# A change to a kernel

A Trainium2 kernel in raw Bass. Each change is traced through the code before it is run; then its result is given, and at the end why.

## The kernel

This version passes the check below. Parts that the changes do not touch are left out, as marked.

~~~python
from contextlib import ExitStack
import concourse.bass as bass
from concourse import mybir
ALU = mybir.AluOpType
ACT = mybir.ActivationFunctionType
AX_X = mybir.AxisListType.X
F32 = mybir.dt.float32
F32R = mybir.dt.float32r
P = 128
EPS = 1e-5
def gated_attention_and_experts(nc, x, ctx_in, g_xattn, g_ffn, ln1_g, ln1_b, ln2_g, ln2_b,
                                wq, wk, wv, wfc, wg, ws1, ws3, ws2, we1, we3, we2, out):
    B, L, D = x.shape
    E, _, F = we1.shape
    HEADS = 16
    HD = D // HEADS
    SCALE = float(HD) ** -0.5
    NT = B * L // P
    HG = HEADS // 2
    CG = HG * HD
    NE = E + 1
    FH = F // P
    CH = 4
    NC = NT // CH
    CT = CH * P
    UP = 2 * F
    WUP = NE * UP
    WALL = WUP + NE * FH * D
    WSL = WALL // NT
    VW = 2 * HD + 2
    NHP = HEADS // 2
# ... lines 32 to 35 left out
    with ExitStack() as stack:
        def sb(name, shape, dt=F32):
            return stack.enter_context(nc.sbuf_tensor(name, shape, dt))
        def sem(name):
            return stack.enter_context(nc.semaphore(name))
        x_sb = sb("x_sb", [P, NT, D])
        c_sb = sb("c_sb", [P, NT, D])
        w_raw = sb("w_raw", [P, WALL])
        w_hi = sb("w_hi", [P, WALL], F32R)
        w_lo = sb("w_lo", [P, WALL], F32R)
        xT_hi = sb("xT_hi", [P, NC, CT], F32R)
        xT_lo = sb("xT_lo", [P, NC, CT], F32R)
# ... lines 48 to 50 left out
        wfc_sb = sb("wfc_sb", [P, D])
# ... lines 52 to 58 left out
        ident = sb("ident", [P, P])
# ... lines 60 to 62 left out
        mv = sb("mv", [P, 2, 2, 2])
        var_eps = sb("var_eps", [P, 2])
        var_x = sb("var_x", [P, 1])
        var_x_eps = sb("var_x_eps", [P, 1])
        rstd_x = sb("rstd_x", [P, 1])
        scale_in = sb("scale_in", [P, 2, 2])
        var2_eps = sb("var2_eps", [P, 1])
        minus_half = sb("minus_half", [P, 2])
        eps = sb("eps", [P, 2])
        norm = sb("norm", [P, 2, 2, D])
# ... lines 73 to 76 left out
        q_blk = sb("q_blk", [P, 2, 2, P])
        v_mov = sb("v_mov", [P, 2, NHP, 2, VW])
        row_max = sb("row_max", [P, 2, HEADS])
        prob = sb("prob", [P, 2, HEADS, L])
        probT = sb("probT", [P, 2, NHP, P])
        inv_sum = sb("inv_sum", [P, NHP, 2])
        attn = sb("attn", [P, 2, D])
        attnT = sb("attnT", [P, 2, D])
        stats2 = sb("stats2", [P, 6])
        mv2 = sb("mv2", [P, 2, 2])
        rs2 = sb("rs2", [P, 2])
        xn2 = sb("xn2", [P, 2, D])
        gt = sb("gt", [P, NT, E])
        gt2 = sb("gt2", [P, NT, E])
        pick1 = sb("pick1", [P, NT, E])
        pick2 = sb("pick2", [P, NT, E])
        key = sb("key", [P, NT, E])
# ... lines 94 to 101 left out
        h_hi = sb("h_hi", [P, 2, FH, CT], F32R)
        h_lo = sb("h_lo", [P, 2, FH, CT], F32R)
        ps = stack.enter_context(nc.psum_tensor("ps", [P, 8, 512], F32))
        p_in = ps[:, 0, 0:2 * D].rearrange("p (a d) -> p a d", a=2)
        p_kq = ps[:, 1, 0:4 * L].rearrange("p (a l) -> p a l", a=4)
        p_v = ps[:, 1, 256:256 + 2 * CG].rearrange("p (a h d) -> p a h d", a=2, d=HD)
        p_s = ps[:, 2:4, :].rearrange("p g (h k) -> p (g h) k", k=L)
        p_pT = ps[:, 4:6, :]
        p_o = ps[:, 6, 0:NHP * 2 * VW].rearrange("p (h b v) -> p h b v", h=NHP, b=2)
        p_out = ps[:, 7, 0:D]
# ... lines 112 to 115 left out
        w_all_in = sem("w_all_in")
# ... lines 117 to 121 left out
        v_static = sem("v_static")
# ... lines 123 to 125 left out
        aggr_done = sem("aggr_done")
        scale_step = sem("scale_step")
        scale_ready = sem("scale_ready")
        var2_done = sem("var2_done")
        norm_ready = sem("norm_ready")
        norm_turned = sem("norm_turned")
        sT_ready = sem("sT_ready")
        kqv_ready = sem("kqv_ready")
        k_out = sem("k_out")
        kqv_out = sem("kqv_out")
        k_masked = sem("k_masked")
        s_ready = sem("s_ready")
        max_done = sem("max_done")
        s_shifted = sem("s_shifted")
        exp_done = sem("exp_done")
        prob_turned = sem("prob_turned")
        probT_a = sem("probT_a")
        probT_b = sem("probT_b")
        o_ready = sem("o_ready")
        inv_done = sem("inv_done")
        attn_ready = sem("attn_ready")
        attn_turned = sem("attn_turned")
        attnT_ready = sem("attnT_ready")
        fc_ready = sem("fc_ready")
        x2_ready = sem("x2_ready")
        stats2_done = sem("stats2_done")
        aggr2_done = sem("aggr2_done")
        rs2_done = sem("rs2_done")
        xn2_ready = sem("xn2_ready")
        xn2_turned = sem("xn2_turned")
        xT_hi_ready = sem("xT_hi_ready")
        xT_lo_ready = sem("xT_lo_ready")
        w_hi_ready = sem("w_hi_ready")
        w_split = sem("w_split")
# ... lines 160 to 173 left out
        FIRST, LAST = -3, NT + 3
        LOOP_FROM = 4
        LOOP_TO = LOOP_FROM + 2 * ((NT - 3 - LOOP_FROM) // 2)
        def attention_steps(eng, step):
            for t in range(FIRST, LOOP_FROM):
                step(t, t % 2)
            with eng.Fori(0, (LOOP_TO - LOOP_FROM) // 2) as j:
                for u in range(2):
                    step(j * 2 + (LOOP_FROM + u), (LOOP_FROM + u) % 2)
            for t in range(LOOP_TO, LAST + 1):
                step(t, t % 2)
        def within(i):
            return not isinstance(i, int) or 0 <= i < NT
        def reused(i, n=2):
            return not isinstance(i, int) or i >= n
        UNITS = 2 * NE
        def expert_units(eng, first, unit):
            first()
            with eng.Fori(0, NC // 2 - 1) as j:
                for n in range(UNITS):
                    unit(j, n, True)
            for n in range(UNITS):
                unit(NC // 2 - 1, n, n < UNITS - 1)
        def chunk_of(j, n):
            return j * 2 + n // NE
        def w_up(w, e, which, f):
            at = e * UP + which * F + f * P
            return w[:, at:at + P]
        def w_down(w, e, f):
            at = WUP + (e * FH + f) * D
            return w[:, at:at + D]
        def xT_tile(t, i):
            flat = t[:, :, :].rearrange("p c t -> p (c t)")
            return flat[:, i * P:(i + 1) * P] if isinstance(i, int) else flat[:, bass.ts(i, P)]
        @block.sync
        def _(sp):
            q = NT // 4
            sp.dma_start(c_sb[:, 0:q, :], ct[:, 0:q, :]).then_inc(c_in[0], 16)
            sp.dma_start(x_sb[:, 0:q, :], xt[:, 0:q, :]).then_inc(x_in[0], 16)
            for k in range(1, 4):
                sp.dma_start(c_sb[:, k * q:(k + 1) * q, :], ct[:, k * q:(k + 1) * q, :]).then_inc(c_in[k], 16)
                sp.dma_start(x_sb[:, k * q:(k + 1) * q, :], xt[:, k * q:(k + 1) * q, :]).then_inc(x_in[k], 16)
            up = w_raw[:, 0:WUP].rearrange("p (e w f) -> p e w f", e=NE, w=2)
            down = w_raw[:, WUP:WALL].rearrange("p (e d) -> p e d", e=NE * FH)
            sp.dma_start(up[:, 0:E, 0, :], we1.rearrange("e d f -> d e f")).then_inc(w_all_in, 16)
            sp.dma_start(up[:, 0:E, 1, :], we3.rearrange("e d f -> d e f")).then_inc(w_all_in, 16)
            sp.dma_start(up[:, E, 0, :], ws1).then_inc(w_all_in, 16)
            sp.dma_start(up[:, E, 1, :], ws3).then_inc(w_all_in, 16)
            sp.dma_start(down[:, 0:E * FH, :], we2.rearrange("e (h f) d -> f (e h) d", f=P)).then_inc(w_all_in, 16)
            sp.dma_start(down[:, E * FH:NE * FH, :], ws2.rearrange("(h f) d -> f h d", f=P)).then_inc(w_all_in, 16)
            with sp.Fori(0, NC) as c:
                sp.wait_ge(acc_done, (c + 1) * (NE * CH))
                sp.dma_start(ot[:, bass.ts(c, CH), :], x_sb[:, bass.ts(c, CH), :]).then_inc(out_done, 16)
            sp.wait_ge(out_done, 16 * NC)
        @block.gpsimd
        def _(pool):
# ... lines 230 to 249 left out
            SC = 6
            def step(t, b):
                i = t + 3
                m = 1 - b
                if within(i):
                    pool.wait_ge(aggr_done, i + 1)
                    if reused(i):
                        pool.wait_ge(norm_ready, i - 1)
                    at = i * SC + 1
                    pool.tensor_tensor(var_eps[:, :], mv[:, m, :, 1], eps[:, :], ALU.add).then_inc(scale_step, 1)
                    pool.wait_ge(scale_step, at + 1)
                    pool.tensor_tensor(scale_in[:, m, :], var_eps[:, :], minus_half[:, :],
                                       ALU.pow).then_inc(scale_step, 1)
                    pool.wait_ge(scale_step, at + 2)
                    one = scale_in[:, m, 1:2]
                    pool.tensor_tensor(var_x[:, :], mv[:, m, 1, 1:2], one, ALU.mult).then_inc(scale_step, 1)
                    pool.wait_ge(scale_step, at + 3)
                    pool.tensor_tensor(var_x[:, :], var_x[:, :], one, ALU.mult).then_inc(scale_step, 1)
                    pool.wait_ge(scale_step, at + 4)
                    pool.tensor_tensor(var_x_eps[:, :], var_x[:, :], eps[:, 0:1], ALU.add).then_inc(scale_step, 1)
                    pool.wait_ge(scale_step, at + 5)
                    pool.tensor_tensor(rstd_x[:, :], var_x_eps[:, :], minus_half[:, 0:1],
                                       ALU.pow).then_inc(scale_step, 1)
                    pool.wait_ge(scale_step, at + 6)
                    pool.tensor_tensor(one, rstd_x[:, :], one, ALU.mult).then_inc(scale_ready, 1)
                    pool.wait_ge(scale_ready, i + 1)
                i = t - 2
                if within(i):
                    pool.wait_ge(aggr2_done, i + 1)
                    pool.tensor_tensor(var2_eps[:, :], mv2[:, b, 1:2], eps[:, 0:1], ALU.add).then_inc(var2_done, 1)
                    pool.wait_ge(var2_done, i + 1)
                    if reused(i):
                        pool.wait_ge(xn2_ready, i - 1)
                    pool.tensor_tensor(rs2[:, b:b + 1], var2_eps[:, :], minus_half[:, 0:1],
                                       ALU.pow).then_inc(rs2_done, 1)
                    pool.wait_ge(rs2_done, i + 1)
                i = t + 1
                if within(i):
                    pool.wait_ge(k_out, i + 1)
                    if reused(i):
                        pool.wait_ge(s_ready, i - 1)
                    shape = [P, 2, HG, L]
                    pool.tensor_tensor(k_mask[:, m, :, :, :],
                                       k_st[:, m, :, :].unsqueeze(2).broadcast_to(shape),
                                       head_mask[:, :].unsqueeze(1).unsqueeze(3).broadcast_to(shape),
                                       ALU.mult).then_inc(k_masked, 1)
                if within(t):
                    if isinstance(t, int) and t == 0:
                        pool.wait_ge(w_all_in, 96)
                    s = slice(t * WSL, (t + 1) * WSL) if isinstance(t, int) else bass.ts(t, WSL)
                    pool.tensor_copy(w_hi[:, s], w_raw[:, s]).then_inc(w_hi_ready, 1)
                    pool.wait_ge(w_hi_ready, t + 1)
                    pool.tensor_tensor(w_lo[:, s], w_raw[:, s], w_hi[:, s].bitcast(F32),
                                       ALU.subtract).then_inc(w_split, 1)
            attention_steps(pool, step)
            def low(j, n, f):
                u = j * UNITS + n
                m = n % 2
                pool.wait_ge(h_hi_done, u * FH + f + 1)
                pool.tensor_tensor(h_lo[:, m, f, :], h[:, f, :], h_hi[:, m, f, :].bitcast(F32),
                                   ALU.subtract).then_inc(h_lo_done, 1)
            def unit(j, n, more):
                if more:
                    for f in range(FH):
                        low(j, n + 1, f)
            expert_units(pool, lambda: [low(0, 0, f) for f in range(FH)], unit)
        @block.scalar
        def _(act):
# ... lines 318 to 326 left out
            def step(t, b):
                i = t - 2
                if within(i):
                    act.wait_ge(attn_turned, i + 1)
                    if reused(i):
                        act.wait_ge(fc_ready, i - 1)
                    act.activation(attnT[:, b, :], p_out, ACT.Copy).then_inc(attnT_ready, 1)
                i = t + 1
                m = 1 - b
                if within(i):
                    act.wait_ge(norm_turned, i + 1)
                    if reused(i):
                        act.wait_ge(kqv_ready, i - 1)
                    act.activation(sT[:, m, :], p_in[:, 0, :], ACT.Identity, bias=ln_sb[:, 1:2], scale=ln_sb[:, 0:1])
                    act.activation(tT[:, m, :], p_in[:, 1, :], ACT.Identity, bias=ln_sb[:, 3:4],
                                   scale=ln_sb[:, 2:3]).then_inc(sT_ready, 1)
                i = t - 1
                if within(i):
                    act.wait_ge(prob_turned, i + 1)
                    if reused(i):
                        act.wait_ge(o_ready, i - 1)
                    act.activation(probT[:, m, 0:NHP // 2, :].rearrange("p h q -> p (h q)"), p_pT[:, 0, :],
                                   ACT.Copy).then_inc(probT_a, 1)
                i = t + 1
                if within(i):
                    act.wait_ge(kqv_ready, i + 1)
                    if reused(i):
                        act.wait_ge(k_masked, i - 1)
                        act.wait_ge(s_ready, i - 1)
                        act.wait_ge(o_ready, i - 1)
                    act.activation(k_st[:, m, :, :], p_kq[:, 0:2, :], ACT.Copy).then_inc(k_out, 1)
                    if isinstance(i, int) and i == 0:
                        act.wait_ge(v_static, 1)
                    for s in range(2):
                        r = slice(L * s, L * s + L)
                        act.activation(q_blk[r, m, :, r], p_kq[r, 2:4, :], ACT.Copy)
                    for s in range(2):
                        r = slice(L * s, L * s + L)
                        last = act.activation(v_mov[r, m, :, :, HD * s:HD * s + HD],
                                              p_v[r, :, :, :].rearrange("p a h d -> p h a d"), ACT.Copy)
                    last.then_inc(kqv_out, 1)
                if within(t):
                    act.wait_ge(s_shifted, t + 1)
                    act.activation(prob[:, b, :, :], prob[:, b, :, :], ACT.Exp, scale=SCALE).then_inc(exp_done, 1)
                i = t - 4
                if within(i):
                    act.wait_ge(xn2_turned, i + 1)
                    act.activation(xT_tile(xT_hi, i), p_out, ACT.Copy).then_inc(xT_hi_ready, 1)
# ... lines 375 to 392 left out
            def unit(j, n, more):
                if more:
                    hidden(j, n + 1)
            expert_units(act, lambda: hidden(0, 0), unit)
        @block.vector
        def _(dve):
# ... lines 399 to 403 left out
            def step(t, b):
                m = 1 - b
                i = t + 3
                if within(i):
                    if reused(i, 1):
                        dve.wait_ge(aggr_done, i)
                    if reused(i):
                        dve.wait_ge(norm_ready, i - 1)
                i = t - 2
                if within(i):
                    if reused(i, 1):
                        dve.wait_ge(aggr2_done, i)
                    if reused(i):
                        dve.wait_ge(xn2_ready, i - 1)
                if within(t):
                    dve.wait_ge(s_ready, t + 1)
                    if reused(t):
                        dve.wait_ge(prob_turned, t - 1)
                    dve.tensor_reduce(row_max[:, b, :], p_s, AX_X, ALU.max).then_inc(max_done, 1)
                    dve.wait_ge(max_done, t + 1)
                    dve.tensor_tensor(prob[:, b, :, :], p_s,
                                      row_max[:, b, :].unsqueeze(2).broadcast_to([P, HEADS, L]),
                                      ALU.subtract).then_inc(s_shifted, 1)
                i = t - 1
                if within(i):
                    dve.wait_ge(prob_turned, i + 1)
                    if reused(i):
                        dve.wait_ge(o_ready, i - 1)
                    dve.tensor_copy(probT[:, m, NHP // 2:NHP, :].rearrange("p h q -> p (h q)"),
                                    p_pT[:, 1, :]).then_inc(probT_b, 1)
                i = t - 2
                if within(i):
                    dve.wait_ge(fc_ready, i + 1)
                    if isinstance(i, int) and i == 0:
                        dve.wait_ge(gate_ready, 1)
                    dve.scalar_tensor_tensor(out=x_sb[:, i, :], in0=p_out, scalar=gate[:, 0:1], in1=x_sb[:, i, :],
                                             op0=ALU.mult, op1=ALU.add).then_inc(x2_ready, 1)
                    dve.wait_ge(x2_ready, i + 1)
                i = t - 3
                if within(i):
                    dve.wait_ge(rs2_done, i + 1)
                    if reused(i):
                        dve.wait_ge(xn2_turned, i - 1)
                    dve.tensor_scalar(xn2[:, m, :], x_sb[:, i, :], mv2[:, m, 0:1], rs2[:, m:m + 1], ALU.subtract,
                                      ALU.mult).then_inc(xn2_ready, 1)
                i = t - 2
# ... lines 450 to 452 left out
                if within(i):
# ... lines 454 to 460 left out
                    dve.bn_stats(stats[:, 0, :], c_sb[:, i, :])
                    dve.bn_stats(stats[:, 1, :], x_sb[:, i, :]).then_inc(stats_done, 1)
                if within(t - 2):
                    dve.wait_ge(stats2_done, t - 1)
# ... lines 465 to 473 left out
                if within(t - 2):
                    dve.bn_aggr(mv2[:, b, :], stats2[:, :]).then_inc(aggr2_done, 1)
# ... lines 476 to 489 left out
                i = t - 4
                if within(i):
                    dve.wait_ge(xT_hi_ready, i + 1)
                    dve.tensor_tensor(xT_tile(xT_lo, i), p_out, xT_tile(xT_hi, i).bitcast(F32),
                                      ALU.subtract).then_inc(xT_lo_ready, 1)
                i = t + 2
                if within(i):
                    dve.wait_ge(scale_ready, i + 1)
                    if reused(i):
                        dve.wait_ge(norm_turned, i - 1)
                    dve.tensor_scalar(norm[:, b, 0, :], c_sb[:, i, :], mv[:, b, 0, 0:1], scale_in[:, b, 0:1],
                                      ALU.subtract, ALU.mult)
                    dve.tensor_scalar(norm[:, b, 1, :], x_sb[:, i, :], mv[:, b, 1, 0:1], scale_in[:, b, 1:2],
                                      ALU.subtract, ALU.mult).then_inc(norm_ready, 1)
# ... lines 504 to 508 left out
            def then(instruction):
                count[0] += 1
                instruction.then_inc(route, 1)
                dve.wait_ge(route, count[0])
            full = [P, NT, E]
            def spread(v):
                return v[:, :].unsqueeze(2).broadcast_to(full)
# ... lines 516 to 539 left out
            def hidden(j, n):
                u = j * UNITS + n
                first = isinstance(j, int) and j == 0
                for f in range(FH):
                    dve.wait_ge(u_ready, u * FH + f + 1)
                    dve.wait_ge(silu_done, u * FH + f + 1)
                    if not (first and n == 0):
                        dve.wait_ge(h_lo_done, (u - 1) * FH + f + 1)
                    dve.tensor_tensor(h[:, f, :], ps[:, 2 * f + 1, :], sg[:, f, :], ALU.mult).then_inc(h_done, 1)
# ... lines 549 to 564 left out
        def _(pe):
            pe.wait_ge(consts_ready, 1)
            pe.wait_ge(w_in, 64)
            def step(t, b):
                m = 1 - b
                if within(t):
                    pe.wait_ge(kqv_out, t + 1)
# ... lines 572 to 578 left out
                i = t - 2
                if within(i):
                    pe.wait_ge(attn_ready, i + 1)
                    if reused(i, 3):
                        pe.wait_ge(xT_lo_ready, i - 2)
                    pe.transpose(p_out, attn[:, b, :], ident[:, :]).then_inc(attn_turned, 1)
                i = t + 1
                if within(i):
                    pe.wait_ge(norm_ready, i + 1)
                    if reused(i, 1):
                        pe.wait_ge(sT_ready, i)
                    pe.transpose(p_in[:, 0, :], norm[:, m, 0, :], ident[:, :])
                    pe.transpose(p_in[:, 1, :], norm[:, m, 1, :], ident[:, :]).then_inc(norm_turned, 1)
                i = t - 1
                if within(i):
                    pe.wait_ge(exp_done, i + 1)
                    if reused(i, 1):
                        pe.wait_ge(probT_a, i)
                        pe.wait_ge(probT_b, i)
                    flat = prob[:, m, :, :].rearrange("p h k -> p (h k)")
                    for hp in range(NHP):
                        last = pe.transpose(ps[:, 4 + hp // 4, (hp % 4) * P:(hp % 4 + 1) * P],
                                            flat[:, hp * P:(hp + 1) * P], ident[:, :])
                    last.then_inc(prob_turned, 1)
                i = t - 2
                if within(i):
                    pe.wait_ge(attnT_ready, i + 1)
                    pe.matmul(p_out, attnT[:, b, :], wfc_sb[:, :], start=True, stop=True).then_inc(fc_ready, 1)
                i = t + 1
                if within(i):
                    pe.wait_ge(sT_ready, i + 1)
                    if reused(i, 1):
                        pe.wait_ge(kqv_out, i)
# ... lines 612 to 622 left out
                i = t - 1
                if within(i):
                    pe.wait_ge(probT_a, i + 1)
                    pe.wait_ge(probT_b, i + 1)
# ... lines 627 to 632 left out
                i = t - 4
                if within(i):
                    pe.wait_ge(xn2_ready, i + 1)
                    if within(i + 2):
                        pe.wait_ge(x2_ready, i + 3)
                    else:
                        pe.wait_ge(xT_lo_ready, i)
                    pe.transpose(p_out, xn2[:, b, :], ident[:, :]).then_inc(xn2_turned, 1)
# ... lines 641 to 687 left out
_INS = ['x', 'ctx_1024', 'g_xattn', 'g_ffn', 'L0_xattn_ln1_g', 'L0_xattn_ln1_b', 'L0_xattn_ln2_g', 'L0_xattn_ln2_b',
        'L0_xattn_Wq', 'L0_xattn_Wk', 'L0_xattn_Wv', 'L0_xattn_Wfc', 'L0_ffn_Wg', 'L0_ffn_Ws1', 'L0_ffn_Ws3',
        'L0_ffn_Ws2', 'L0_ffn_We1', 'L0_ffn_We3', 'L0_ffn_We2']
_OUTS = [((64, 64, 128), 'float32')]
def kernel(**inputs):
# ... lines 693 to 698 left out
    for name in _INS:
        a = _np.ascontiguousarray(inputs[name])
        arrays[f"in_{name}_dram"] = a
        args.append(nc.dram_tensor(f"in_{name}_dram", a.shape, _mybir.dt.from_np(a.dtype), kind="ExternalInput").ap())
    for i, (shape, dtype) in enumerate(_OUTS):
        dt = _mybir.dt.from_np(_np.dtype(dtype))
        args.append(nc.dram_tensor(f"out_{i}_dram", shape, dt, kind="ExternalOutput").ap())
# ... lines 706 to 710 left out
~~~

## The check

Each version is built for the chip and then run in the instruction-level simulator with its race detector on. The run must end, and the outputs must be finite and agree with the reference within bounds. A version can fail by a data race, a semaphore race, a deadlock, NaN or inf, wrong values, a read of memory that it has not written, or a refusal by the build. The simulator fills memory that was never written with NaN and refuses most reads of bytes that still belong to an earlier tile.

## Change 1, to the kernel above

~~~diff
--- before.py
+++ after.py
@@ -63,10 +63,9 @@
         mv = sb("mv", [P, 2, 2, 2])
         var_eps = sb("var_eps", [P, 2])
         var_x = sb("var_x", [P, 1])
-        var_x_eps = sb("var_x_eps", [P, 1])
-        rstd_x = sb("rstd_x", [P, 1])
+        var_b_eps = sb("var_b_eps", [P, 2])
+        rstd_b = sb("rstd_b", [P, 2, 2])
         scale_in = sb("scale_in", [P, 2, 2])
-        var2_eps = sb("var2_eps", [P, 1])
         minus_half = sb("minus_half", [P, 2])
         eps = sb("eps", [P, 2])
         norm = sb("norm", [P, 2, 2, D])
@@ -84,13 +83,8 @@
         attnT = sb("attnT", [P, 2, D])
         stats2 = sb("stats2", [P, 6])
         mv2 = sb("mv2", [P, 2, 2])
-        rs2 = sb("rs2", [P, 2])
+        xT_f32 = sb("xT_f32", [P, 2, D])
         xn2 = sb("xn2", [P, 2, D])
-        gt = sb("gt", [P, NT, E])
-        gt2 = sb("gt2", [P, NT, E])
-        pick1 = sb("pick1", [P, NT, E])
-        pick2 = sb("pick2", [P, NT, E])
-        key = sb("key", [P, NT, E])
         order = sb("order", [P, E])
         top1 = sb("top1", [P, NT])
         top2 = sb("top2", [P, NT])
@@ -99,10 +93,13 @@
         wgt = sb("wgt", [P, NT, NE])
         sg = c_sb[:, 0:FH * CH, :].rearrange("p (f c) d -> p f (c d)", f=FH)
         h = c_sb[:, FH * CH:2 * FH * CH, :].rearrange("p (f c) d -> p f (c d)", f=FH)
+        gt, gt2, pick1, pick2, key = (
+            c_sb[:, k:k + 2, :].rearrange("p a (t e) -> p (a t) e", e=E) for k in range(2 * FH * CH, 2 * FH * CH + 10, 2))
         h_hi = sb("h_hi", [P, 2, FH, CT], F32R)
         h_lo = sb("h_lo", [P, 2, FH, CT], F32R)
         ps = stack.enter_context(nc.psum_tensor("ps", [P, 8, 512], F32))
         p_in = ps[:, 0, 0:2 * D].rearrange("p (a d) -> p a d", a=2)
+        p_x2 = ps[:, 0, 2 * D:3 * D]
         p_kq = ps[:, 1, 0:4 * L].rearrange("p (a l) -> p a l", a=4)
         p_v = ps[:, 1, 256:256 + 2 * CG].rearrange("p (a h d) -> p a h d", a=2, d=HD)
         p_s = ps[:, 2:4, :].rearrange("p g (h k) -> p (g h) k", k=L)
@@ -127,20 +124,21 @@
         scale_step = sem("scale_step")
         scale_ready = sem("scale_ready")
         var2_done = sem("var2_done")
+        tail_step = sem("tail_step")
         norm_ready = sem("norm_ready")
         norm_turned = sem("norm_turned")
         sT_ready = sem("sT_ready")
         kqv_ready = sem("kqv_ready")
         k_out = sem("k_out")
-        kqv_out = sem("kqv_out")
+        q_out = sem("q_out")
+        v_out = sem("v_out")
         k_masked = sem("k_masked")
         s_ready = sem("s_ready")
         max_done = sem("max_done")
         s_shifted = sem("s_shifted")
         exp_done = sem("exp_done")
         prob_turned = sem("prob_turned")
-        probT_a = sem("probT_a")
-        probT_b = sem("probT_b")
+        probT_done = sem("probT_done")
         o_ready = sem("o_ready")
         inv_done = sem("inv_done")
         attn_ready = sem("attn_ready")
@@ -150,7 +148,7 @@
         x2_ready = sem("x2_ready")
         stats2_done = sem("stats2_done")
         aggr2_done = sem("aggr2_done")
-        rs2_done = sem("rs2_done")
+        xT_f32_ready = sem("xT_f32_ready")
         xn2_ready = sem("xn2_ready")
         xn2_turned = sem("xn2_turned")
         xT_hi_ready = sem("xT_hi_ready")
@@ -171,8 +169,8 @@
         y_ready = sem("y_ready")
         acc_done = sem("acc_done")
         block = stack.enter_context(nc.Block())
-        FIRST, LAST = -3, NT + 3
-        LOOP_FROM = 4
+        FIRST, LAST = -3, NT + 4
+        LOOP_FROM = 6
         LOOP_TO = LOOP_FROM + 2 * ((NT - 3 - LOOP_FROM) // 2)
         def attention_steps(eng, step):
             for t in range(FIRST, LOOP_FROM):
@@ -205,6 +203,8 @@
         def xT_tile(t, i):
             flat = t[:, :, :].rearrange("p c t -> p (c t)")
             return flat[:, i * P:(i + 1) * P] if isinstance(i, int) else flat[:, bass.ts(i, P)]
+        def w_slice(t):
+            return slice(t * WSL, (t + 1) * WSL) if isinstance(t, int) else bass.ts(t, WSL)
         @block.sync
         def _(sp):
             q = NT // 4
@@ -249,40 +249,50 @@
             pool.wait_ge(scale_step, 1)
             SC = 6
             def step(t, b):
-                i = t + 3
                 m = 1 - b
+                i = t + 2
+                i2 = t - 4
                 if within(i):
                     pool.wait_ge(aggr_done, i + 1)
                     if reused(i):
                         pool.wait_ge(norm_ready, i - 1)
                     at = i * SC + 1
-                    pool.tensor_tensor(var_eps[:, :], mv[:, m, :, 1], eps[:, :], ALU.add).then_inc(scale_step, 1)
+                    one = scale_in[:, b, 1:2]
+                    pool.tensor_tensor(var_eps[:, :], mv[:, b, :, 1], eps[:, :], ALU.add).then_inc(scale_step, 1)
                     pool.wait_ge(scale_step, at + 1)
-                    pool.tensor_tensor(scale_in[:, m, :], var_eps[:, :], minus_half[:, :],
+                    pool.tensor_tensor(scale_in[:, b, :], var_eps[:, :], minus_half[:, :],
                                        ALU.pow).then_inc(scale_step, 1)
                     pool.wait_ge(scale_step, at + 2)
-                    one = scale_in[:, m, 1:2]
-                    pool.tensor_tensor(var_x[:, :], mv[:, m, 1, 1:2], one, ALU.mult).then_inc(scale_step, 1)
+                    pool.tensor_tensor(var_x[:, :], mv[:, b, 1, 1:2], one, ALU.mult).then_inc(scale_step, 1)
                     pool.wait_ge(scale_step, at + 3)
                     pool.tensor_tensor(var_x[:, :], var_x[:, :], one, ALU.mult).then_inc(scale_step, 1)
                     pool.wait_ge(scale_step, at + 4)
-                    pool.tensor_tensor(var_x_eps[:, :], var_x[:, :], eps[:, 0:1], ALU.add).then_inc(scale_step, 1)
+                    pool.tensor_tensor(var_b_eps[:, 0:1], var_x[:, :], eps[:, 0:1], ALU.add).then_inc(scale_step, 1)
+                if within(i2):
+                    pool.wait_ge(aggr2_done, i2 + 1)
+                    pool.tensor_tensor(var_b_eps[:, 1:2], mv2[:, b, 1:2], eps[:, 0:1], ALU.add).then_inc(var2_done, 1)
+                    pool.wait_ge(var2_done, i2 + 1)
+                if within(i):
                     pool.wait_ge(scale_step, at + 5)
-                    pool.tensor_tensor(rstd_x[:, :], var_x_eps[:, :], minus_half[:, 0:1],
+                    cols = slice(0, 2 if within(i2) else 1)
+                    if within(i2) and reused(i2):
+                        pool.wait_ge(xn2_ready, i2 - 1)
+                    pool.tensor_tensor(rstd_b[:, b, cols], var_b_eps[:, cols], minus_half[:, cols],
                                        ALU.pow).then_inc(scale_step, 1)
                     pool.wait_ge(scale_step, at + 6)
-                    pool.tensor_tensor(one, rstd_x[:, :], one, ALU.mult).then_inc(scale_ready, 1)
+                    pool.tensor_tensor(one, rstd_b[:, b, 0:1], one, ALU.mult).then_inc(scale_ready, 1)
                     pool.wait_ge(scale_ready, i + 1)
-                i = t - 2
-                if within(i):
-                    pool.wait_ge(aggr2_done, i + 1)
-                    pool.tensor_tensor(var2_eps[:, :], mv2[:, b, 1:2], eps[:, 0:1], ALU.add).then_inc(var2_done, 1)
-                    pool.wait_ge(var2_done, i + 1)
-                    if reused(i):
-                        pool.wait_ge(xn2_ready, i - 1)
-                    pool.tensor_tensor(rs2[:, b:b + 1], var2_eps[:, :], minus_half[:, 0:1],
-                                       ALU.pow).then_inc(rs2_done, 1)
-                    pool.wait_ge(rs2_done, i + 1)
+                elif within(i2):
+                    if reused(i2):
+                        pool.wait_ge(xn2_ready, i2 - 1)
+                    pool.tensor_tensor(rstd_b[:, b, 1:2], var_b_eps[:, 1:2], minus_half[:, 1:2],
+                                       ALU.pow).then_inc(tail_step, 1)
+                    pool.wait_ge(tail_step, i2 - (NT - 6) + 1)
+                if within(t):
+                    pool.wait_ge(w_hi_ready, t + 1)
+                    s = w_slice(t)
+                    pool.tensor_tensor(w_lo[:, s], w_raw[:, s], w_hi[:, s].bitcast(F32),
+                                       ALU.subtract).then_inc(w_split, 1)
                 i = t + 1
                 if within(i):
                     pool.wait_ge(k_out, i + 1)
@@ -293,14 +303,11 @@
                                        k_st[:, m, :, :].unsqueeze(2).broadcast_to(shape),
                                        head_mask[:, :].unsqueeze(1).unsqueeze(3).broadcast_to(shape),
                                        ALU.mult).then_inc(k_masked, 1)
-                if within(t):
-                    if isinstance(t, int) and t == 0:
-                        pool.wait_ge(w_all_in, 96)
-                    s = slice(t * WSL, (t + 1) * WSL) if isinstance(t, int) else bass.ts(t, WSL)
-                    pool.tensor_copy(w_hi[:, s], w_raw[:, s]).then_inc(w_hi_ready, 1)
-                    pool.wait_ge(w_hi_ready, t + 1)
-                    pool.tensor_tensor(w_lo[:, s], w_raw[:, s], w_hi[:, s].bitcast(F32),
-                                       ALU.subtract).then_inc(w_split, 1)
+                i = t - 5
+                if within(i):
+                    pool.wait_ge(xT_f32_ready, i + 1)
+                    pool.tensor_tensor(xT_tile(xT_lo, i), xT_f32[:, m, :], xT_tile(xT_hi, i).bitcast(F32),
+                                       ALU.subtract).then_inc(xT_lo_ready, 1)
             attention_steps(pool, step)
             def low(j, n, f):
                 u = j * UNITS + n
@@ -325,14 +332,12 @@
             act.wait_ge(small_in, 16 * 7)
             act.activation(gate[:, :], gate_raw[:, :], ACT.Tanh).then_inc(gate_ready, 1)
             def step(t, b):
-                i = t - 2
-                if within(i):
-                    act.wait_ge(attn_turned, i + 1)
-                    if reused(i):
-                        act.wait_ge(fc_ready, i - 1)
-                    act.activation(attnT[:, b, :], p_out, ACT.Copy).then_inc(attnT_ready, 1)
+                m = 1 - b
+                i = t - 1
+                if within(i):
+                    act.wait_ge(s_shifted, i + 1)
+                    act.activation(prob[:, m, :, :], prob[:, m, :, :], ACT.Exp, scale=SCALE).then_inc(exp_done, 1)
                 i = t + 1
-                m = 1 - b
                 if within(i):
                     act.wait_ge(norm_turned, i + 1)
                     if reused(i):
@@ -340,38 +345,56 @@
                     act.activation(sT[:, m, :], p_in[:, 0, :], ACT.Identity, bias=ln_sb[:, 1:2], scale=ln_sb[:, 0:1])
                     act.activation(tT[:, m, :], p_in[:, 1, :], ACT.Identity, bias=ln_sb[:, 3:4],
                                    scale=ln_sb[:, 2:3]).then_inc(sT_ready, 1)
-                i = t - 1
-                if within(i):
-                    act.wait_ge(prob_turned, i + 1)
-                    if reused(i):
-                        act.wait_ge(o_ready, i - 1)
-                    act.activation(probT[:, m, 0:NHP // 2, :].rearrange("p h q -> p (h q)"), p_pT[:, 0, :],
-                                   ACT.Copy).then_inc(probT_a, 1)
+                i = t - 2
+                if within(i):
+                    act.wait_ge(attn_turned, i + 1)
+                    if reused(i):
+                        act.wait_ge(fc_ready, i - 1)
+                    act.activation(attnT[:, b, :], p_out, ACT.Copy).then_inc(attnT_ready, 1)
                 i = t + 1
                 if within(i):
                     act.wait_ge(kqv_ready, i + 1)
                     if reused(i):
                         act.wait_ge(k_masked, i - 1)
                         act.wait_ge(s_ready, i - 1)
-                        act.wait_ge(o_ready, i - 1)
                     act.activation(k_st[:, m, :, :], p_kq[:, 0:2, :], ACT.Copy).then_inc(k_out, 1)
                     if isinstance(i, int) and i == 0:
                         act.wait_ge(v_static, 1)
                     for s in range(2):
                         r = slice(L * s, L * s + L)
-                        act.activation(q_blk[r, m, :, r], p_kq[r, 2:4, :], ACT.Copy)
+                        last = act.activation(q_blk[r, m, :, r], p_kq[r, 2:4, :], ACT.Copy)
+                    last.then_inc(q_out, 1)
+                i = t - 1
+                if within(i):
+                    for half in range(2):
+                        act.wait_ge(prob_turned, i * 2 + half + 1)
+                        if reused(i) and half == 0:
+                            act.wait_ge(o_ready, i - 1)
+                        act.activation(probT[:, m, half * NHP // 2:(half + 1) * NHP // 2, :].rearrange("p h q -> p (h q)"),
+                                       p_pT[:, half, :], ACT.Copy).then_inc(probT_done, 1)
+                i = t - 5
+                if within(i):
+                    act.wait_ge(xn2_turned, i + 1)
+                    act.activation(xT_tile(xT_hi, i), p_x2, ACT.Copy)
+                    if reused(i):
+                        act.wait_ge(xT_lo_ready, i - 1)
+                    act.activation(xT_f32[:, m, :], p_x2, ACT.Copy).then_inc(xT_f32_ready, 1)
+                i = t + 1
+                if within(i):
+                    if isinstance(i, int) and i == 0:
+                        act.wait_ge(v_static, 2)
+                    if reused(i):
+                        act.wait_ge(o_ready, i - 1)
                     for s in range(2):
                         r = slice(L * s, L * s + L)
                         last = act.activation(v_mov[r, m, :, :, HD * s:HD * s + HD],
                                               p_v[r, :, :, :].rearrange("p a h d -> p h a d"), ACT.Copy)
-                    last.then_inc(kqv_out, 1)
+                    last.then_inc(v_out, 1)
                 if within(t):
-                    act.wait_ge(s_shifted, t + 1)
-                    act.activation(prob[:, b, :, :], prob[:, b, :, :], ACT.Exp, scale=SCALE).then_inc(exp_done, 1)
-                i = t - 4
-                if within(i):
-                    act.wait_ge(xn2_turned, i + 1)
-                    act.activation(xT_tile(xT_hi, i), p_out, ACT.Copy).then_inc(xT_hi_ready, 1)
+                    if isinstance(t, int) and t == 0:
+                        act.wait_ge(w_all_in, 96)
+                    s = w_slice(t)
+                    act.activation(w_hi[:, s], w_raw[:, s], ACT.Copy).then_inc(w_hi_ready, 1)
             attention_steps(act, step)
             act.wait_ge(logits_ready, 1)
             act.activation(gt[:, :, :], ps[:, 6, 0:NT * E].rearrange("p (t e) -> p t e", e=E), ACT.Exp,
@@ -403,50 +426,33 @@
             dve.memset(v_mov[L:P, :, :, :, 2 * HD + 1:2 * HD + 2], 1.0).then_inc(v_static, 1)
             def step(t, b):
                 m = 1 - b
-                i = t + 3
-                if within(i):
-                    if reused(i, 1):
-                        dve.wait_ge(aggr_done, i)
-                    if reused(i):
-                        dve.wait_ge(norm_ready, i - 1)
-                i = t - 2
+                if within(t + 3):
+                    if reused(t + 3, 1):
+                        dve.wait_ge(aggr_done, t + 3)
+                    if reused(t + 3):
+                        dve.wait_ge(norm_ready, t + 2)
+                i = t - 3
                 if within(i):
                     if reused(i, 1):
                         dve.wait_ge(aggr2_done, i)
-                    if reused(i):
-                        dve.wait_ge(xn2_ready, i - 1)
-                if within(t):
-                    dve.wait_ge(s_ready, t + 1)
-                    if reused(t):
-                        dve.wait_ge(prob_turned, t - 1)
-                    dve.tensor_reduce(row_max[:, b, :], p_s, AX_X, ALU.max).then_inc(max_done, 1)
-                    dve.wait_ge(max_done, t + 1)
-                    dve.tensor_tensor(prob[:, b, :, :], p_s,
-                                      row_max[:, b, :].unsqueeze(2).broadcast_to([P, HEADS, L]),
-                                      ALU.subtract).then_inc(s_shifted, 1)
-                i = t - 1
-                if within(i):
-                    dve.wait_ge(prob_turned, i + 1)
-                    if reused(i):
-                        dve.wait_ge(o_ready, i - 1)
-                    dve.tensor_copy(probT[:, m, NHP // 2:NHP, :].rearrange("p h q -> p (h q)"),
-                                    p_pT[:, 1, :]).then_inc(probT_b, 1)
-                i = t - 2
-                if within(i):
                     dve.wait_ge(fc_ready, i + 1)
                     if isinstance(i, int) and i == 0:
                         dve.wait_ge(gate_ready, 1)
                     dve.scalar_tensor_tensor(out=x_sb[:, i, :], in0=p_out, scalar=gate[:, 0:1], in1=x_sb[:, i, :],
                                              op0=ALU.mult, op1=ALU.add).then_inc(x2_ready, 1)
+                if within(t):
+                    dve.wait_ge(s_ready, t + 1)
+                    if reused(t):
+                        dve.wait_ge(prob_turned, (t - 1) * 2)
+                    dve.tensor_reduce(row_max[:, b, :], p_s, AX_X, ALU.max).then_inc(max_done, 1)
+                    dve.wait_ge(max_done, t + 1)
+                    if within(i):
+                        dve.wait_ge(x2_ready, i + 1)
+                    dve.tensor_tensor(prob[:, b, :, :], p_s,
+                                      row_max[:, b, :].unsqueeze(2).broadcast_to([P, HEADS, L]),
+                                      ALU.subtract).then_inc(s_shifted, 1)
+                elif within(i):
                     dve.wait_ge(x2_ready, i + 1)
-                i = t - 3
-                if within(i):
-                    dve.wait_ge(rs2_done, i + 1)
-                    if reused(i):
-                        dve.wait_ge(xn2_turned, i - 1)
-                    dve.tensor_scalar(xn2[:, m, :], x_sb[:, i, :], mv2[:, m, 0:1], rs2[:, m:m + 1], ALU.subtract,
-                                      ALU.mult).then_inc(xn2_ready, 1)
-                i = t - 2
                 if within(i):
                     dve.bn_stats(stats2[:, :], x_sb[:, i, :]).then_inc(stats2_done, 1)
                 i = t + 3
@@ -460,8 +466,29 @@
                             dve.wait_ge(x_in[k], 16)
                     dve.bn_stats(stats[:, 0, :], c_sb[:, i, :])
                     dve.bn_stats(stats[:, 1, :], x_sb[:, i, :]).then_inc(stats_done, 1)
-                if within(t - 2):
-                    dve.wait_ge(stats2_done, t - 1)
+                i = t + 2
+                if within(i):
+                    dve.wait_ge(scale_ready, i + 1)
+                    if reused(i):
+                        dve.wait_ge(norm_turned, i - 1)
+                    dve.tensor_scalar(norm[:, b, 0, :], c_sb[:, i, :], mv[:, b, 0, 0:1], scale_in[:, b, 0:1],
+                                      ALU.subtract, ALU.mult)
+                    dve.tensor_scalar(norm[:, b, 1, :], x_sb[:, i, :], mv[:, b, 1, 0:1], scale_in[:, b, 1:2],
+                                      ALU.subtract, ALU.mult).then_inc(norm_ready, 1)
+                i = t - 4
+                if within(i):
+                    if within(t + 2):
+                        dve.wait_ge(scale_ready, t + 3)
+                    else:
+                        dve.wait_ge(tail_step, i - (NT - 6) + 1)
+                    if reused(i):
+                        dve.wait_ge(xn2_turned, i - 1)
+                    dve.tensor_scalar(xn2[:, b, :], x_sb[:, i, :], mv2[:, b, 0:1], rstd_b[:, b, 1:2], ALU.subtract,
+                                      ALU.mult).then_inc(xn2_ready, 1)
+                if within(t - 3):
+                    dve.wait_ge(stats2_done, t - 2)
+                    if reused(t - 3):
+                        dve.wait_ge(xn2_ready, t - 4)
                 if within(t + 3):
                     dve.wait_ge(stats_done, t + 4)
                 i = t - 1
@@ -471,8 +498,8 @@
                         r = slice(L * s, L * s + L)
                         last = dve.reciprocal(inv_sum[r, :, :], p_o[r, :, s, 2 * HD:VW])
                     last.then_inc(inv_done, 1)
-                if within(t - 2):
-                    dve.bn_aggr(mv2[:, b, :], stats2[:, :]).then_inc(aggr2_done, 1)
+                if within(t - 3):
+                    dve.bn_aggr(mv2[:, m, :], stats2[:, :]).then_inc(aggr2_done, 1)
                 if within(t + 3):
                     dve.bn_aggr(mv[:, m, 0, :], stats[:, 0, :])
                     dve.bn_aggr(mv[:, m, 1, :], stats[:, 1, :]).then_inc(aggr_done, 1)
@@ -487,20 +514,6 @@
                             p_o[r, :, s, 0:2 * HD].rearrange("p h (s d) -> p h s d", s=2),
                             inv_sum[r, :, :].unsqueeze(3).broadcast_to([L, NHP, 2, HD]), ALU.mult)
                     last.then_inc(attn_ready, 1)
-                i = t - 4
-                if within(i):
-                    dve.wait_ge(xT_hi_ready, i + 1)
-                    dve.tensor_tensor(xT_tile(xT_lo, i), p_out, xT_tile(xT_hi, i).bitcast(F32),
-                                      ALU.subtract).then_inc(xT_lo_ready, 1)
-                i = t + 2
-                if within(i):
-                    dve.wait_ge(scale_ready, i + 1)
-                    if reused(i):
-                        dve.wait_ge(norm_turned, i - 1)
-                    dve.tensor_scalar(norm[:, b, 0, :], c_sb[:, i, :], mv[:, b, 0, 0:1], scale_in[:, b, 0:1],
-                                      ALU.subtract, ALU.mult)
-                    dve.tensor_scalar(norm[:, b, 1, :], x_sb[:, i, :], mv[:, b, 1, 0:1], scale_in[:, b, 1:2],
-                                      ALU.subtract, ALU.mult).then_inc(norm_ready, 1)
             attention_steps(dve, step)
             dve.tensor_copy(wg_hi[:, :], wg_raw[:, :]).then_inc(wg_hi_ready, 1)
             dve.wait_ge(wg_hi_ready, 1)
@@ -567,8 +580,17 @@
             pe.wait_ge(w_in, 64)
             def step(t, b):
                 m = 1 - b
+                i = t + 1
+                if within(i):
+                    pe.wait_ge(norm_ready, i + 1)
+                    if reused(i, 1):
+                        pe.wait_ge(sT_ready, i)
+                    if within(t - 6):
+                        pe.wait_ge(xT_f32_ready, t - 5)
+                    pe.transpose(p_in[:, 0, :], norm[:, m, 0, :], ident[:, :])
+                    pe.transpose(p_in[:, 1, :], norm[:, m, 1, :], ident[:, :]).then_inc(norm_turned, 1)
                 if within(t):
-                    pe.wait_ge(kqv_out, t + 1)
+                    pe.wait_ge(q_out, t + 1)
                     pe.wait_ge(k_masked, t + 1)
                     if reused(t, 1):
                         pe.wait_ge(s_shifted, t)
@@ -576,39 +598,11 @@
                         last = pe.matmul(ps[:, 2 + g, :], q_blk[:, b, g, :],
                                          k_mask[:, b, g, :, :].rearrange("p h k -> p (h k)"), start=True, stop=True)
                     last.then_inc(s_ready, 1)
-                i = t - 2
-                if within(i):
-                    pe.wait_ge(attn_ready, i + 1)
-                    if reused(i, 3):
-                        pe.wait_ge(xT_lo_ready, i - 2)
-                    pe.transpose(p_out, attn[:, b, :], ident[:, :]).then_inc(attn_turned, 1)
-                i = t + 1
-                if within(i):
-                    pe.wait_ge(norm_ready, i + 1)
-                    if reused(i, 1):
-                        pe.wait_ge(sT_ready, i)
-                    pe.transpose(p_in[:, 0, :], norm[:, m, 0, :], ident[:, :])
-                    pe.transpose(p_in[:, 1, :], norm[:, m, 1, :], ident[:, :]).then_inc(norm_turned, 1)
-                i = t - 1
-                if within(i):
-                    pe.wait_ge(exp_done, i + 1)
-                    if reused(i, 1):
-                        pe.wait_ge(probT_a, i)
-                        pe.wait_ge(probT_b, i)
-                    flat = prob[:, m, :, :].rearrange("p h k -> p (h k)")
-                    for hp in range(NHP):
-                        last = pe.transpose(ps[:, 4 + hp // 4, (hp % 4) * P:(hp % 4 + 1) * P],
-                                            flat[:, hp * P:(hp + 1) * P], ident[:, :])
-                    last.then_inc(prob_turned, 1)
-                i = t - 2
-                if within(i):
-                    pe.wait_ge(attnT_ready, i + 1)
-                    pe.matmul(p_out, attnT[:, b, :], wfc_sb[:, :], start=True, stop=True).then_inc(fc_ready, 1)
                 i = t + 1
                 if within(i):
                     pe.wait_ge(sT_ready, i + 1)
                     if reused(i, 1):
-                        pe.wait_ge(kqv_out, i)
+                        pe.wait_ge(v_out, i)
                     for which, w, src in ((0, wk_sb, sT), (1, wq_sb, tT)):
                         for g in range(2):
                             for s in range(2):
@@ -620,24 +614,43 @@
                                              wv_sb[:, :].rearrange("p (h o d) -> p o h d", o=2, d=HD)[:, o, :, :],
                                              start=True, stop=True)
                     last.then_inc(kqv_ready, 1)
+                i = t - 2
+                if within(i):
+                    pe.wait_ge(attn_ready, i + 1)
+                    if reused(i, 1):
+                        pe.wait_ge(x2_ready, i)
+                    pe.transpose(p_out, attn[:, b, :], ident[:, :]).then_inc(attn_turned, 1)
                 i = t - 1
                 if within(i):
-                    pe.wait_ge(probT_a, i + 1)
-                    pe.wait_ge(probT_b, i + 1)
+                    pe.wait_ge(exp_done, i + 1)
+                    flat = prob[:, m, :, :].rearrange("p h k -> p (h k)")
+                    for half in range(2):
+                        if reused(i, 1):
+                            pe.wait_ge(probT_done, i * 2 - 1 + half)
+                        for hp in range(half * NHP // 2, (half + 1) * NHP // 2):
+                            last = pe.transpose(ps[:, 4 + half, (hp % 4) * P:(hp % 4 + 1) * P],
+                                                flat[:, hp * P:(hp + 1) * P], ident[:, :])
+                        last.then_inc(prob_turned, 1)
+                i = t - 2
+                if within(i):
+                    pe.wait_ge(attnT_ready, i + 1)
+                    pe.matmul(p_out, attnT[:, b, :], wfc_sb[:, :], start=True, stop=True).then_inc(fc_ready, 1)
+                i = t - 5
+                if within(i):
+                    pe.wait_ge(xn2_ready, i + 1)
+                    if not within(t + 1) and reused(i, 1):
+                        pe.wait_ge(xT_f32_ready, i)
+                    pe.transpose(p_x2, xn2[:, m, :], ident[:, :]).then_inc(xn2_turned, 1)
+                i = t - 1
+                if within(i):
+                    pe.wait_ge(v_out, i + 1)
+                    pe.wait_ge(probT_done, i * 2 + 2)
                     if reused(i, 1):
                         pe.wait_ge(attn_ready, i)
                     for hp in range(NHP):
                         last = pe.matmul(p_o[:, hp, :, :].rearrange("p b v -> p (b v)"), probT[:, m, hp, :],
                                          v_mov[:, m, hp, :, :].rearrange("p b v -> p (b v)"), start=True, stop=True)
                     last.then_inc(o_ready, 1)
-                i = t - 4
-                if within(i):
-                    pe.wait_ge(xn2_ready, i + 1)
-                    if within(i + 2):
-                        pe.wait_ge(x2_ready, i + 3)
-                    else:
-                        pe.wait_ge(xT_lo_ready, i)
-                    pe.transpose(p_out, xn2[:, b, :], ident[:, :]).then_inc(xn2_turned, 1)
             attention_steps(pe, step)
             pe.wait_ge(xT_lo_ready, NT)
             pe.wait_ge(wg_split, 1)
~~~

### Trace

1. The hunks, in order.
 - Tiles: `var_b_eps`, `rstd_b`, `xT_f32` arrive; `var_x_eps`, `rstd_x`, `var2_eps`, `rs2` go. `gt, gt2, pick1, pick2, key` become views of `c_sb`. `p_x2` is bank 0, columns 256:384.
 - Semaphores: `tail_step`, `q_out`, `v_out`, `probT_done`, `xT_f32_ready` replace `kqv_out`, `probT_a`, `probT_b`, `rs2_done`.
 - Loop: `LAST = NT + 4`, `LOOP_FROM = 6`; helper `w_slice`.
 - Pool: one pow for both variances, tail branch, `w_lo` moved, `xT_lo` gained.
 - ACT: reordered; gains half 1 of `probT`, `xT_f32`, `w_hi`.
 - DVE: x2 at t-3, xn2 at t-4, norm moved up; loses `probT` and `xT_lo`.
 - PE: reordered; `p_x2` at t-5; `prob_turned` twice per tile.

2. Sizes and loop. The output shape gives D=128 and NT=64*64/128=32; HD=8, NHP=8, VW=18. `LOOP_TO = 6 + 2*((29-6)//2) = 28`. Static steps are -3..5 and 28..36; the loop runs 6..27. Inside it `within` is always true: t=6 gives t-6=0 and t=27 gives t+3=30, so every index is real. A forced `reused` at t=6 with i=1 waits for 0, which is harmless. `b` stays t%2.

3. Space and views. `xT_f32` costs 1024 B, and five [P,NT,E] tiles leave, so the total falls unless E is tiny. E and F are bound in inputs not printed. The views match [P,NT,E] when 2*128/E = 32, so E=8; with FH=2 they cover tiles 16..25, clear of `sg` (0..7) and `h` (8..15). Could ACT write `gt` while DVE still reads `c_sb`? ACT waits `logits_ready`, which follows PE's `xT_lo_ready` NT; the last norm reads lie behind `norm_ready` 32 in that chain. Ordered.

4. Pool's scale chain. Increments per tile: add, pow, mult, mult, add, pow = 6 = SC, then `scale_ready`. At t=-2, i=0, i2=-6, so `cols` is 0:1. At t=10, i=12, i2=6: column 0 is complete at `at + 5`, column 1 at `var2_done` 7, then one pow over 2 columns against `minus_half[:, 0:2]`, all SBUF. At t=29, i=31, i2=25 is the last pair. At t=30 the `elif` has i2=26, `tail_step` 26-26+1 = 1; t=35 gives 6. DVE's xn2 takes `scale_ready` t+3 exactly while t+2 is within, otherwise the same `tail_step` formula. That matches on both sides.

5. Parities and reuse. `bn_aggr(mv2[:, m, :])` for t-3 has parity m, and next step Pool reads i2=t-4 under `b`: the same slot. Before overwriting, DVE waits `xn2_ready` t-4, so tile t-5, the slot's previous owner, is consumed, and Pool's read precedes it in that chain. `rstd_b[:, b, 1]` is guarded by `xn2_ready` i2-1, and `xn2` by `xn2_turned` i-1. `xT_f32[:, m]` for t-5 has parity m on both ACT and Pool, with reuse held by `xT_lo_ready` i-1. `stats2` waits `aggr2_done` i; `bn_stats` of x2 waits `x2_ready` i+1 on either branch.

6. Does bank 0, now shared by `p_in` and `p_x2`, collide? The Trainium skill's PSUM page says PE writes against another engine's access on one bank and quadrant collide even on disjoint columns. PE's `p_in` for t+1 waits `sT_ready` t+1 and `xT_f32_ready` t-5, so both ACT reads of tile t-6 are over. `p_x2` for t-5 follows PE's kqv block, whose `sT_ready` t+2 means ACT has finished `p_in`. At t=5 there is no earlier `p_x2`; t=6 waits for 1. At t=31, with no `p_in`, the transpose waits `xT_f32_ready` 26; at t=36, 31. Written bits clear per bank, but nothing accumulates there. No overlap remains.

7. Other banks. Bank 7: the attn transpose waits `x2_ready` i, fc waits `attnT_ready`, DVE waits `fc_ready`. Banks 4 and 5: half 0 of tile i waits `probT_done` 2i-1, half 1 waits 2i; ACT increments 2i+1 then 2i+2, so each wait names its own bank's reader. Bank 1: kqv of t+1 waits `v_out` t+1, whose increment follows the k, q and v copies on ACT, a strict FIFO queue per the skill's PSUM page. Banks 2, 3: `s_shifted` t. Bank 6: `attn_ready` i.

8. Deadlock, step t.
 - DVE: x2(t-3) needs `fc_ready` from PE t-1; then `s_ready` t+1.
 - PE: `p_in` needs norm of t+1 (DVE t-1); s needs `q_out` (ACT t-1) and `k_masked` t+1 (Pool t-1); kqv needs `sT_ready` (ACT t); the attn transpose needs x2(t-3), DVE's first work, requiring only PE t-1.
 - ACT: exp of t-1 needs DVE t-1; `probT` needs PE t; xT needs `p_x2` of PE t; v needs `o_ready` t, PE's last op, which needs only the earlier `probT` of ACT t; then `w_hi`.
 - Pool: the scale chain needs DVE t-1; `w_lo` needs the end of ACT t; `k_mask` t+1 comes later.
 
 Is Pool's wait for the end of ACT t circular? ACT t needs `k_masked` t, from Pool t-2, and PE t needs Pool t-1. ACT t's `xT_lo_ready` t-6 comes from Pool t-2. DVE's norm of t+2 needs Pool t's chain, issued before the `w_hi_ready` wait. No cycle.

9. First and last trips. t=-3: DVE aggregates tile 0; t=-2: Pool scales it, DVE norms it; t=-1: PE turns it, and ACT makes k, q, v. t=0: ACT stops at `w_all_in` 96, six loads of 16, which wait on nothing. At the tail, x2 ends at t=34, xn2 at 35, and the `p_x2` transpose with `xT_lo` at 36, so `xT_lo_ready` reaches 32 for PE.

10. `act.wait_ge(v_static, 2)` is new; the only printed increment is the last memset of `v_mov`. Hunk offsets (+23 before and at line 403) show no added line. If the total were 1, ACT would hang at t=-1. The lines before that memset are left out, so a first increment there is unseen. A wait for 1 before the q copies and for 2 before the v copies fits two ordered increments on DVE, but that is not proved.

11. Removed waits and names. `xT_hi_ready` is no longer incremented, and its printed waiter is gone too. Printed waits on `kqv_out`, `probT_a`, `probT_b` and `rs2_done` are all replaced. `w_hi` is written by ACT before Pool reads it under `w_hi_ready`; `w_split` still follows. `xT_lo` on Pool has only SBUF operands, as the skill's ban on GpSimd in PSUM requires. `xT_f32` is an fp32 copy, so the subtraction keeps its value.

12. Weighing: no printed line leaves an access unordered, a wait unmet or a slot misread. The riskiest new access is `p_x2` beside `p_in` in bank 0, closed by `pe.wait_ge(xT_f32_ready, t - 5)` together with kqv's `sT_ready` wait. The residual doubt is the first `v_static` increment, in lines left out. The forecast is a pass.

Verdict before the run: it passes the check (chance of passing: 84 in 100).

### Result

The version passed the check.

## Why change 1 passed

A near version deadlocked:

~~~text
DeadlockException: Deadlock detected!
simulate(): machine quiescent with 53 timeline(s) still parked — deadlock:
  core 0 I-187: parked on SemWait { wait: SyncWait { sync_type: semaphore, id: 152, ant_name: Some("w_hi_ready"), wait_mode: sem_ge_imm, wait_value: Some(2), wait_reg: None }, receive_overhead_ns: 35 }
  core 0 I-1894: parked on SemWait { wait: SyncWait { sync_type: semaphore, id: 138, ant_name: Some("o_ready"), wait_mode: sem_ge_imm, wait_value: Some(1), wait_reg: None }, receive_overhead_ns: 7 }
[cut]
~~~

From that version to this one (the hunks that bear on the fault; 3 others are left out):

~~~diff
--- before.py
+++ after.py
@@ -357,16 +358,11 @@
                         act.wait_ge(k_masked, i - 1)
                         act.wait_ge(s_ready, i - 1)
-                        act.wait_ge(o_ready, i - 1)
                     act.activation(k_st[:, m, :, :], p_kq[:, 0:2, :], ACT.Copy).then_inc(k_out, 1)
                     if isinstance(i, int) and i == 0:
-                        act.wait_ge(v_static, 2)
+                        act.wait_ge(v_static, 1)
                     for s in range(2):
                         r = slice(L * s, L * s + L)
-                        act.activation(q_blk[r, m, :, r], p_kq[r, 2:4, :], ACT.Copy)
-                    for s in range(2):
-                        r = slice(L * s, L * s + L)
-                        last = act.activation(v_mov[r, m, :, :, HD * s:HD * s + HD],
-                                              p_v[r, :, :, :].rearrange("p a h d -> p h a d"), ACT.Copy)
-                    last.then_inc(kqv_out, 1)
+                        last = act.activation(q_blk[r, m, :, r], p_kq[r, 2:4, :], ACT.Copy)
+                    last.then_inc(q_out, 1)
                 i = t - 1
                 if within(i):
@@ -384,4 +380,15 @@
                         act.wait_ge(xT_lo_ready, i - 1)
                     act.activation(xT_f32[:, m, :], p_x2, ACT.Copy).then_inc(xT_f32_ready, 1)
+                i = t + 1
+                if within(i):
+                    if isinstance(i, int) and i == 0:
+                        act.wait_ge(v_static, 2)
+                    if reused(i):
+                        act.wait_ge(o_ready, i - 1)
+                    for s in range(2):
+                        r = slice(L * s, L * s + L)
+                        last = act.activation(v_mov[r, m, :, :, HD * s:HD * s + HD],
+                                              p_v[r, :, :, :].rearrange("p a h d -> p h a d"), ACT.Copy)
+                    last.then_inc(v_out, 1)
                 if within(t):
                     if isinstance(t, int) and t == 0:
@@ -637,4 +644,5 @@
                 i = t - 1
                 if within(i):
+                    pe.wait_ge(v_out, i + 1)
                     pe.wait_ge(probT_done, i * 2 + 2)
                     if reused(i, 1):
~~~

It could most easily have broken on ACT's single queue, between the `v_mov` reuse wait and the `probT` copies. This version issues `act.wait_ge(o_ready, i - 1)` after the `probT` block, directly before the v copies.

At t=1 it protects tile 2 and waits for 1. PE raises `o_ready` to 1 for tile 0 in its own step 1, after `pe.wait_ge(probT_done, i * 2 + 2)`, which is 2 for i=0. ACT supplies both increments in the half loop, now ahead of the wait.

The near version had that wait before the `k_st` copy, ahead of `probT`. ACT at t=1 needed `o_ready` 1, PE needed `probT_done` 2, and ACT could not reach the copies.

The message agrees: I-1894 is parked on `o_ready` 1, the value that this ACT wait needs, and I-187 on `w_hi_ready` 2, likely Pool's `w_lo` at t=1. The message names no engine, so I-1894 may instead be a wait of DVE, which reads `p_o` of tile 0 in step 1 and whose wait is in lines left out; it would be held up by the same missing increment. ACT issues that `w_hi` copy at the end of the blocked step.

Moving the wait alone would expose `v_mov`, so the v copies moved with it, signalled by `v_out`, for which PE waits before the o matmuls. The deciding rule comes from the code's wait order and from the Trainium skill's PSUM page: ScalarE's queue is strict FIFO.

On a chip. No chip run of this version is shown, and a pass in the simulator leaves that open.

The trace in hindsight. The forecast was right. Step 8 decided it: it places ACT's v wait on `o_ready` t after "the earlier `probT` of ACT t", the very order that the near version broke.

One clause there is false: "which needs only the earlier `probT` of ACT t". PE's o matmuls in step t also wait for `v_out` t and, from t=2, `attn_ready` t-1, behind PE's other waits. Those two come from ACT t-2 and DVE t-1, so the conclusion stands.

Step 12 ranks bank 0 as the riskiest access; the evidenced risk was the `o_ready` order. Step 10 rested on left-out lines: the run settles that `v_static` reaches 2. Step 3 assumed FH=2 and took E=8 from the shape that the views must have; neither size is printed.

To carry over. When waits and copies are reordered on an in-order engine, check that each wait comes after that engine's own copies on which the awaited result depends. Here ACT's `o_ready` wait for the v copies must follow its `probT` copies of the same step.
